# A change to a kernel

A Trainium2 kernel in raw Bass for eight cores. Each change is traced through the code before it is run; then its result is given, and at the end why.

## The inputs

From the reference program:

~~~python
kernel_name = 'mk_conv_seq_d2_conv_nchw64_r2_8c1685'
~~~

The reference program's inputs, by name, type and shape, before any split over the cores:

~~~text
x: float32 [32, 32, 32, 32]
L0_conv_pe_g: float32 [32]
L0_conv_pe_b: float32 [32]
L0_conv_norm1_g: float32 [2, 32]
L0_conv_norm1_b: float32 [2, 32]
L0_conv_qkv_w: float32 [2, 32, 96]
L0_conv_qkv_b: float32 [2, 96]
L0_conv_proj_w: float32 [2, 32, 32]
L0_conv_proj_b: float32 [2, 32]
L0_conv_rpb: float32 [2, 225, 8]
L0_conv_norm2_g: float32 [2, 32]
L0_conv_norm2_b: float32 [2, 32]
L0_conv_fc1_w: float32 [2, 32, 64]
L0_conv_fc1_b: float32 [2, 64]
L0_conv_fc2_w: float32 [2, 64, 32]
L0_conv_fc2_b: float32 [2, 32]
L1_conv_Wg: float32 [16, 32]
L1_conv_bg: float32 [16]
L1_conv_Wz: float32 [32, 16]
L1_conv_bz: float32 [32]
~~~

## The kernel

This version passes the check below. Parts that the changes do not touch are left out, as marked.

~~~python
from contextlib import ExitStack
import numpy as np
import concourse.bass as bass
from concourse import mybir
F32 = mybir.dt.float32
F32R = mybir.dt.float32r
ACT = mybir.ActivationFunctionType
ALU = mybir.AluOpType
AX_X = mybir.AxisListType.X
P = 128
CORES = 8
C, SIDE = 32, 32
QUAD = P // C
IMGS = QUAD
TOK = SIDE * SIDE
WS, SHIFT, NH = 8, 4, 8
HD = C // NH
WTOK = WS * WS
# ... lines 19 to 22 left out
HALF = 512
HALVES = TOK // HALF
# ... lines 25 to 27 left out
def shape_constants():
# ... lines 29 to 63 left out
    cls = np.zeros((P, 2, WTOK), f)
    off = np.zeros((P, 3, WTOK), f)
# ... lines 66 to 80 left out
def beside(cols):
    at, spans = 0, {}
    for name, a in cols.items():
        spans[name] = (at, at + a.shape[1])
# ... lines 85 to 89 left out
def lay_out(w):
# ... lines 91 to 95 left out
        for name, key, at in (("n1g", "norm1_g", 0), ("n1b", "norm1_b", 0), ("n2g", "norm2_g", 0), ("n2b", "norm2_b", 0),
                              ("qb", "qkv_b", 0), ("kb", "qkv_b", C), ("vb", "qkv_b", 2 * C), ("pb", "proj_b", 0),
                              ("f2b", "fc2_b", 0), ("f1b0_", "fc1_b", 0), ("f1b1_", "fc1_b", C)):
# ... lines 99 to 116 left out
    biases = np.stack([by_query, by_key], 1).reshape(2, 2, WTOK, NH * WTOK)
    return *beside(cols), biases
def build(nc, x, consts, spans, weights, places, biases, out):
    ctx = ExitStack()
    with ctx:
        def sb(name, shape, dt=F32, where=ctx):
            return where.enter_context(nc.sbuf_tensor(name, shape, dt))
        def sem(name):
            return ctx.enter_context(nc.semaphore(name))
        ps = ctx.enter_context(nc.psum_tensor("ps", [P, 8, HALF], F32))
        xa = sb("xa", [P, TOK])
        xb = sb("xb", [P, TOK])
        cst = sb("cst", [P, consts.shape[1]])
        def const(name):
            return cst[:, spans[name][0]:spans[name][1]]
        ident, centre = const("ident"), const("centre")
        img4, head8 = const("img4"), const("head8")
        mask = const("mask").rearrange("p (t m) -> p t m", t=3)
        wts = sb("wts", [P, weights.shape[1]])
        def v(name):
            return wts[:, places[name][0]:places[name][1]]
        byq = sb("byq", [P, 2, NH * WTOK])
        byk = sb("byk", [P, 2, NH * WTOK])
        bmq = sb("bmq", [P, 4, NH, WTOK], F32R)
        bst = sb("bst", [P, 2, NH * WTOK], F32R)
        byr = sb("byr", [P, NH * WTOK], F32R)
# ... lines 143 to 166 left out
        ys = sb("ys", [P, 2, HALF])
# ... lines 168 to 171 left out
        sq = sb("sq", [P, HALVES, HALF])
        lnv = sb("lnv", [P, HALVES, HALF])
        rs = sb("rs", [P, HALVES, HALF])
        ge = sb("ge", [P, 2, 2, HALF])
        qm = sb("qm", [P, 2, 4, 2, WTOK], F32R)
        kbx = sb("kbx", [P, 2, 4, NH, WTOK], F32R)
        qx = sb("qx", [P, 2, 2, NH, WTOK])
        keyhot = sb("keyhot", [P, P], F32R)
        cls = sb("cls", [P, P], F32R)
        off = sb("off", [P, 3, WTOK], F32R)
        ind = sb("ind", [P, 4, P], F32R)
        vx = sb("vx", [P, 2, 4, NH, 32])
# ... lines 184 to 187 left out
        mxx = sb("mxx", [P, 2, NH, WTOK], F32R)
        mneg = sb("mneg", [P, 2, 32])
        mrow = sb("mrow", [P, 32])
        ex = sb("ex", [P, 2, 4, HALF])
        e3 = ex[:].rearrange("p b t n -> p (b t) n")
        nd = sb("nd", [P, 2, 4, WTOK])
        lden = sb("lden", [P, 4 * WTOK])
        rden = sb("rden", [P, 2, 4, WTOK])
# ... lines 196 to 206 stand in the diff
            [sem(f"s_{n}{h}") for h in range(HALVES)]
            for n in "cen al sq var ln rstd norm aff f1 gelu half f2 mres".split()]
        (a_hs, a_qk, a_v, a_q32, a_k32, a_qm, a_kb, a_qx, a_vx, a_mx, a_red, a_mt, a_mxx, a_s, a_exp,
         a_pv, a_nd, a_den, a_ld, a_rden, a_ots, a_pr, a_res, a_kbd) = [sem("a_" + n) for n in (
             "hs qk v q32 k32 qm kb qx vx mx red mt mxx s exp pv nd den ld rden ots pr res kbd".split())]
        (n_hi, n_lo, n_mx, n_red, n_m8, n_mt, n_cr, n_g, n_gv, n_s, n_exp, n_pv, n_y, n_z, n_nd, n_rcp, n_tmp,
         n_res, n_zero) = [sem("n_" + n) for n in (
             "hi lo mx red m8 mt cr g gv s exp pv y z nd rcp tmp res zero".split())]
        n_ops = [sem(f"n_ops{i}") for i in range(QUAD)]
        n_c = [sem(f"n_c{u}") for u in range(HALVES * IMGS)]
        n_first = [sem(f"n_first{n}") for n in range(2)]
        n_xq = [sem(f"n_xq{u}") for u in range(HALVES * IMGS)]
        n_out = [sem(f"n_out{n}") for n in range(2)]
# ... lines 220 to 222 left out
        def units(n, body):
            for i in range(n):
                body(i // 2, i % 2, lambda off: 0 <= i + off < n)
        share = const("share")
        def half_cols(t, h):
            return t[:, h * HALF:(h + 1) * HALF]
        def turned(h):
            first = h * HALF + SHIFT * SIDE
            count = min(HALF, TOK - first)
            return [(first, count, 0)] + [(0, HALF - count, count)] * (count < HALF)
        centres = ps[:, 4:8, 0:P]
        spreads = ps[:, 4:8, P:2 * P]
        def quarter(n, h, j):
            return (h * HALF + j * P + (SHIFT * SIDE if n == 4 else 0)) % TOK
        def centred(pe, n, h, src):
            for j in range(QUAD):
                at = quarter(n, h, j)
                for i in range(QUAD):
                    r = slice(C * i, C * i + C)
                    mm = nc.tensor.matmul(centres[C * j:C * j + C, i], centre[r, r], src[r, at:at + P], start=True, stop=True)
            mm.then_inc(s_cen[h], 1)
        def variances(pe, n, h):
            pe.wait_ge(s_sq[h], n + 1)
            for i in range(QUAD):
                for j in range(QUAD):
                    r = slice(C * j, C * j + C)
# ... lines 249 to 258 left out
        def centred_pairs(pe, n, h, src):
            for c in range(2):
                for j in range(QUAD):
                    at = quarter(n, h, j)
                    for i in (2 * c, 2 * c + 1):
                        r = slice(C * i, C * i + C)
                        mm = nc.tensor.matmul(ps[C * j:C * j + C, 2 + i % 2, P * c:P * c + P], centre[r, r], src[r, at:at + P],
# ... lines 266 to 269 left out
        def variances_pairs(pe, n, h):
            pe.wait_ge(s_sq[h], n + 1)
            for c in range(2):
                for i in range(QUAD):
                    for j in (2 * c, 2 * c + 1):
                        r = slice(C * j, C * j + C)
# ... lines 276 to 284 left out
        def logs_pairs(act, n, h):
            act.wait_ge(s_var[h], n + 1)
            nc.scalar.activation(lnv[:, h].rearrange("p (c b t) -> p c b t", c=2, b=2), two_banks(2 * P), ACT.Ln,
                                 bias=const("eps")).then_inc(s_ln[h], 1)
# ... lines 289 to 295 stand in the diff
        def squares(act, n, h):
            act.wait_ge(s_cen[h], n + 1)
            nc.scalar.activation(sq[:, h].rearrange("p (i t) -> p i t", i=QUAD), centres, ACT.Square).then_inc(s_sq[h], 1)
        def logs(act, n, h):
            act.wait_ge(s_var[h], n + 1)
            nc.scalar.activation(lnv[:, h].rearrange("p (j t) -> p j t", j=QUAD), spreads, ACT.Ln,
                                 bias=const("eps")).then_inc(s_ln[h], 1)
        def reciprocals(act, n, h):
            act.wait_ge(s_ln[h], n + 1)
            after(act, s_norm[h], n)
            nc.scalar.activation(rs[:, h], lnv[:, h], ACT.Exp, scale=-0.5).then_inc(s_rstd[h], 1)
# ... lines 307 to 309 left out
        def normalised(dve, n, h, src, dst):
            dve.wait_ge(s_rstd[h], n + 1)
            at = quarter(n, h, 0)
            count = min(HALF, TOK - at)
            for first, to, size in ((at, 0, count), (0, count, HALF - count)):
                if size:
                    o = slice(h * HALF + to, h * HALF + to + size)
# ... lines 317 to 326 stand in the diff
            nc.scalar.add_instruction(mybir.InstLoadActFuncSet(name=nc.get_next_instruction_name(), act_func_set_id=number))
        def hidden(h, f):
            return ps[:, (2, 4)[h] + f, :]
        def folded(blk, h):
            first = 2 if h == 0 or blk == 0 else 6
            return ps[:, first:first + 2, 0:HALF // 2]
        def expand(pe, blk, h):
            pe.wait_ge(s_norm[h], 2 * blk + 3)
            for i in range(QUAD):
                for f in range(2):
                    r, o = slice(C * i, C * i + C), C * ((i + f) % QUAD)
                    at = 3 * C + C * f
                    mm = nc.tensor.matmul(hidden(h, f)[o:o + C], level[r, blk, at:at + C], half_cols(hn, h)[r],
# ... lines 340 to 345 left out
        def contract(pe, blk, h):
            pe.wait_ge(s_gelu[h], 2 * blk + 2)
            for first in range(2):
                for i in range(QUAD):
                    for part in range(2):
                        f = (first + part) % 2
                        g = C * ((i + f) % QUAD)
                        mm = nc.tensor.matmul(folded(blk, h)[C * i:C * i + C, part], v(f"r2{blk}")[g:g + C, C * f:C * f + C],
                                              ge[g:g + C, h, f, part * (HALF // 2):(part + 1) * (HALF // 2)],
                                              start=(first == 0), stop=(first == 1))
                if first == 0:
                    mm.then_inc(s_half[h], 1)
                    pe.wait_ge(s_half[h], blk + 1)
            mm.then_inc(s_f2[h], 1)
        def mlp_residual(dve, blk, h):
            dve.wait_ge(s_f2[h], blk + 1)
            if blk == 1:
                for part in range(2):
                    at = (h * HALF + part * (HALF // 2) + SHIFT * SIDE) % TOK
                    pieces = [(at, 0, min(HALF // 2, TOK - at))]
                    if at + HALF // 2 > TOK:
                        pieces.append((0, TOK - at, at + HALF // 2 - TOK))
                    for first, to, size in pieces:
                        own = xb[:, first:first + size]
                        op = nc.vector.scalar_tensor_tensor(own, folded(blk, h)[:, part, to:to + size], v("f2b1"), own, ALU.add, ALU.add)
                op.then_inc(s_mres[h], 1)
                return
            for part in range(2):
                o = slice(h * HALF + part * (HALF // 2), h * HALF + (part + 1) * (HALF // 2))
                bank, from_rows, to_rows = [t.rearrange("p (y x) -> p y x", x=SIDE) for t in (folded(blk, h)[:, part], xa[:, o], xb[:, o])]
                for x0, x1, tx in ((SHIFT, SIDE, 0), (0, SHIFT, SIDE - SHIFT)):
                    op = nc.vector.scalar_tensor_tensor(to_rows[:, :, tx:tx + x1 - x0], bank[:, :, x0:x1], v("f2b0"),
                                                        from_rows[:, :, x0:x1], ALU.add, ALU.add)
            op.then_inc(s_mres[h], 1)
# ... lines 380 to 409 left out
        def att_tensor(pe, u0, n, mlp, ahead, src):
            blk = u0 // n
            end = u0 + n
            late_tokens = u0 + 2 if blk == 1 else None
            def values(u, b, keyed):
                pe.wait_ge(a_hs, u + 1)
                pe.wait_ge(a_k32, keyed)
                after(pe, a_vx, u)
                if u == end - 1:
# ... lines 419 to 421 left out
            def queries_keys(u, b):
                pe.wait_ge(a_hs, u + 1)
# ... lines 424 to 426 left out
                after(pe, a_res, u - 3 if u == end - 1 else u - 4)
# ... lines 428 to 430 left out
            def max_scores(u, b, at):
                t = TILES[at]
                if at == 0:
# ... lines 434 to 439 stand in the diff
                        pe.wait_ge(a_kbd, blk + 1)
                after(pe, a_red, 4 * u + at - 1)
                nc.tensor.matmul(ps[:, 2 + at % 2, :], qm[:, b, t].rearrange("p j n -> p (j n)"),
                                 kbx[:, b, t].rearrange("p h m -> p (h m)"), start=True, stop=True).then_inc(a_mx, 1)
            def exp_scores(u, b, within):
# ... lines 445 to 447 left out
                for w in range(2):
                    for i in range(IMGS):
                        r = slice(C * i, C * i + C)
# ... lines 451 to 454 left out
                for i in range(IMGS):
                    o = ps[:, EXP_BANKS[i], :]
                    nc.tensor.matmul(o, keyhot[:], bst[:, blk], start=False, stop=False)
                    if kind is not None:
                        nc.tensor.matmul(o, cls[:], off[:, kind].unsqueeze(1).broadcast_to([P, NH, WTOK]),
# ... lines 460 to 478 left out
            def denominators(u, b):
                pe.wait_ge(a_nd, u + 1)
                nc.tensor.matmul(pdn, const("shift"), nd[:, b].rearrange("p i n -> p (i n)"),
                                 start=True, stop=True).then_inc(a_den, 1)
            def project(u, b, valued):
                pe.wait_ge(a_ots, u + 1)
                pe.wait_ge(a_vx, valued)
                if not last_of_block(u):
                    after(pe, a_res, u)
                for w in range(2):
                    for i in range(IMGS):
                        mm = nc.tensor.matmul(ppr(u)[C * i:C * i + C, w, :], wp[:, blk, w, :], ots[:, b, i, :],
                                              start=True, stop=True)
                mm.then_inc(a_pr, 1)
            def first_half_norm(part):
                if part == 0:
                    pe.wait_ge(a_res, u0 + n // 2)
                    pe.wait_ge(a_mxx, end - 1)
# ... lines 497 to 499 left out
            def second_half_norm(part):
                if part == 0:
                    pe.wait_ge(s_mres[1], 1)
                    centred_pairs(pe, 3, 1, xb)
                else:
                    variances_pairs(pe, 3, 1)
# ... lines 506 to 513 stand in the diff
            max_scores(u0, 0, 2)
            max_scores(u0, 0, 3)
            queries_keys(u0 + 1, 1)
            ahead(2)
            for u in range(u0, end):
                b = u % 2
                late = u >= end - 3
                waiting = late_tokens is not None and u == u0
                if u == end - 2:
                    exp_scores(u, b, first_half_norm)
                elif waiting:
                    exp_scores(u, b, second_half_norm)
                else:
                    exp_scores(u, b, lambda part: None)
                if late:
# ... lines 529 to 535 stand in the diff
                    pe.wait_ge(s_ln[0], mlp + 1)
                if waiting:
                    pe.wait_ge(s_ln[1], 4)
                max_scores(u + 1, 1 - b, 0)
                max_scores(u + 1, 1 - b, 1)
# ... lines 541 to 546 stand in the diff
                max_scores(u + 1, 1 - b, 3)
                if blk == 0 and u == u0:
                    pe.wait_ge(s_fold, FOLDED)
                sums(u, b)
                if waiting:
                    queries_keys(u + 2, b)
                if u - 2 >= u0 and not late:
                    project(u - 2, b, min(u + 2, end))
# ... lines 555 to 567 stand in the diff
        def att_scalar(act, u0, n, mlp, ahead):
            blk = u0 // n
            end = u0 + n
# ... lines 571 to 581 left out
            def max_queries(u, b):
                act.wait_ge(a_q32, u + 1)
                after(act, a_mx, 4 * u - 4)
                for a in range(2):
                    for j in range(2):
                        r = slice(64 * a + C * j, 64 * a + C * j + C)
                        op = nc.scalar.activation(pairs(qm, b, a)[r, :, j], q32[r, b], ACT.Copy)
# ... lines 589 to 593 left out
            def values(u, b):
# ... lines 595 to 598 left out
                for w in range(2):
                    r = slice(64 * w, 64 * w + 64)
                    for e in range(2):
                        at = 8 * e + HD * w
                        op = nc.scalar.activation(
                            vx[r, b].rearrange("p i (g e) c -> p i g e c", e=2)[:, :, :, e, at:at + HD],
                            pvv[r, :, :, e], ACT.Copy)
                op.then_inc(a_vx, 1)
            def sums_copy(u, b):
                act.wait_ge(a_pv, u + 1)
                after(act, a_ots, u - 1)
                nc.scalar.activation(nd[:, b].rearrange("p i n -> p (i n)"), po, ACT.Copy).then_inc(a_nd, 1)
# ... lines 611 to 630 left out
            for u in range(u0, end):
                b = u % 2
                waiting = blk == 1 and u == u0
                if u == end - 2:
# ... lines 635 to 637 left out
                for i in range(IMGS):
                    if i == 2 and u == end - 2:
# ... lines 640 to 643 left out
                if u == end - 2:
# ... lines 645 to 647 left out
                if u + 2 < end and not waiting:
# ... lines 649 to 651 left out
                if u + 1 < end:
                    values(u + 1, 1 - b)
                if u + 2 < end and not waiting:
                    max_queries(u + 2, b)
# ... lines 656 to 661 stand in the diff
                if u == end - 2:
                    for f in range(2):
                        gelu(act, blk, 0, f)
# ... lines 665 to 667 left out
            invert_sums(end - 1, 1)
            if blk == 0:
                deviations(act, 3, 0)
        def att_vector(dve, u0, n, tokens, mlp, ahead):
            rows = tokens[:].rearrange("p (y x) -> p y x", x=SIDE)
            blk = u0 // n
            end = u0 + n
            def spread(u, b):
                dve.wait_ge(a_q32, u + 1)
                after(dve, a_s, 4 * u - 4)
                nc.vector.tensor_tensor(
                    qx[:, b], q32[:, b].unsqueeze(2).broadcast_to([P, 2, NH, WTOK]),
                    head8.unsqueeze(1).unsqueeze(3).broadcast_to([P, 2, NH, WTOK]), ALU.mult).then_inc(a_qx, 1)
            def first_keys(u):
                dve.wait_ge(a_k32, u + 1)
                after(dve, a_mx, 4 * u)
                r = slice(64, P)
                for w in range(2):
                    op = nc.vector.scalar_tensor_tensor(
                        pairs(kbx, 0, 1)[r, w], pk[r, w].unsqueeze(1).broadcast_to([64, NH, WTOK]), fold(blk, 1)[r],
                        head8[r].unsqueeze(2).broadcast_to([64, NH, WTOK]), ALU.add, ALU.mult)
                op.then_inc(a_kbd, 1)
            def first_queries(u):
                after(dve, a_s, 4 * u - 4)
                for w in range(2):
                    op = nc.vector.scalar_tensor_tensor(
                        qx[:, 0, w], pq[:, w].unsqueeze(1).broadcast_to([P, NH, WTOK]), fold(blk, 0),
                        head8.unsqueeze(2).broadcast_to([P, NH, WTOK]), ALU.add, ALU.mult)
                op.then_inc(a_qx, 1)
            def maxima(u, b, at):
                t = TILES[at]
                dve.wait_ge(a_mx, 4 * u + at + 1)
                nc.vector.tensor_reduce(mneg[:, b, NH * t:NH * t + NH],
                                        ps[:, 2 + at % 2, :].rearrange("p (h m) -> p h m", h=NH), AX_X, ALU.max,
                                        negate=True).then_inc(a_red, 1)
            def max_spread(u, b):
# ... lines 704 to 707 left out
                nc.vector.tensor_tensor(mxx[:, b].rearrange("p h (s n) -> p (h s) n", s=2),
                                        turned_rows(u).unsqueeze(1).broadcast_to([P, 2 * NH, 32]),
                                        const("hsel").unsqueeze(2).broadcast_to([P, 2 * NH, 32]),
                                        ALU.mult).then_inc(a_mxx, 1)
            def residual(u):
                it, b = divmod(u - u0, 2)
                dve.wait_ge(a_pr, u + 1)
                for w in range(2):
                    window = ppr(u)[:, w, :].rearrange("p (r s) -> p r s", s=WS)
                    for r, count, y in strip(blk, it):
                        at = rows[:, y:y + count, 16 * b + 8 * w:16 * b + 8 * w + 8]
                        op = nc.vector.scalar_tensor_tensor(at, window[:, r:r + count], fold(blk, 3), at,
                                                            ALU.add, ALU.add)
                op.then_inc(a_res, 1)
# ... lines 722 to 724 left out
            for at in range(4):
                maxima(u0, 0, at)
            max_spread(u0, 0)
# ... lines 728 to 733 stand in the diff
                    spread(u + 1, 1 - b)
                if u >= end - 3:
                    residual(u - 2)
                if u + 1 < end:
                    for at in range(4):
                        if u == end - 2 and at == 3:
                            normalised(dve, mlp, 0, tokens, hn)
                        maxima(u + 1, 1 - b, at)
# ... lines 742 to 756 stand in the diff
            def stage(u, it, keyed):
                pool.wait_ge(s_norm[half_of(blk, u)], norm + 1)
                pool.wait_ge(a_kb, keyed)
# ... lines 760 to 767 left out
                op.then_inc(a_hs, 1)
            def spread(u, b, staged):
                pool.wait_ge(a_k32, u + 1)
                after(pool, a_mx, 4 * u - 4)
                pool.wait_ge(a_hs, staged)
                after(pool, a_ots, u - 3)
                for a in range(1 if u == u0 else 2):
                    r = slice(64 * a, 64 * a + 64)
                    nc.gpsimd.tensor_tensor(
                        pairs(kbx, b, a)[r], k32[r, b].unsqueeze(2).broadcast_to([64, 2, NH, WTOK]),
                        head8[r].unsqueeze(1).unsqueeze(3).broadcast_to([64, 2, NH, WTOK]), ALU.mult)\
                        .then_inc(a_kb, 2 if u == u0 else 1)
            def normalise(u, b, spreads):
# ... lines 781 to 783 left out
                nc.gpsimd.tensor_tensor(ots[:, b], nd[:, b], rden[:, b], ALU.mult).then_inc(a_ots, 1)
# ... lines 785 to 809 left out
        def pool_settle(pool, op):
            pool_steps[0] += 1
            op.then_inc(p_set, 1)
            pool.wait_ge(p_set, pool_steps[0])
        def pfold(blk):
            return ps[:, 3, 64 * blk:64 * blk + 64]
        def fold_product(blk, to, w, vector):
            for i in range(QUAD):
                mm = nc.tensor.matmul(pfold(blk)[C * i:C * i + C, to:to + 1], w, vector, start=True, stop=True)
# ... lines 819 to 821 left out
        def fold_tensor(blk):
            nc.tensor.matmul(pfold(blk)[:, 16:16 + C], const("sel")[0:C, :], v(f"rp{blk}")[0:C, :], start=True, stop=True)
            for c in range(3):
                fold_product(blk, c, v(f"rq{blk}")[0:C, c * C:(c + 1) * C], v(f"n1b{blk}")[0:C])
            for f in range(2):
                mm = fold_product(blk, 4 + f, v(f"r1{blk}")[0:C, f * C:(f + 1) * C], v(f"n2b{blk}")[0:C])
            mm.then_inc(s_foldmm, 1)
# ... lines 829 to 834 left out
        def fold_vector(dve, blk):
            dve.wait_ge(s_foldmm, 2)
            for j in range(2):
                nc.vector.tensor_scalar(wp[:, blk, j, :], pfold(blk)[:, 16:16 + C], const("jsel")[:, j:j + 1], None, ALU.mult)
            nc.vector.tensor_scalar(fold(blk, 0), pfold(blk)[:, 0:1], v(f"qb{blk}"), SCALE, ALU.add, ALU.mult)
# ... lines 840 to 845 left out
        def weights_pool(pool, blk):
            own = img4.unsqueeze(2).broadcast_to([P, QUAD, C])
            pool.wait_ge(s_level, blk + 1)
            for n, w in enumerate((wq, wk, wv)):
                op = nc.gpsimd.tensor_tensor(w[:, blk], level[:, blk, C * n:C * n + C].unsqueeze(1).broadcast_to([P, QUAD, C]),
                                             own, ALU.mult)
            op.then_inc(s_wset, 1)
        def gains(pool, blk):
            g = gained[:, blk]
            nc.gpsimd.tensor_scalar(g[:, 0:C], v(f"rq{blk}")[:, 0:C], v(f"n1g{blk}"), SCALE, ALU.mult, ALU.mult)
            nc.gpsimd.tensor_scalar(g[:, C:3 * C], v(f"rq{blk}")[:, C:3 * C], v(f"n1g{blk}"), 0.0, ALU.mult, ALU.add)
            nc.gpsimd.tensor_scalar(g[:, 3 * C:], v(f"r1{blk}"), v(f"n2g{blk}"), 0.0, ALU.mult, ALU.add).then_inc(s_gain, 1)
        def plevel(blk):
            return ps[:, 1, 256 * blk:256 * blk + 3 * C + HID]
        def level_tensor(pe):
            pe.wait_ge(s_gain, 2)
            for blk in range(2):
                mm = nc.tensor.matmul(plevel(blk), centre, gained[:, blk], start=True, stop=True)
            mm.then_inc(s_lvl, 1)
        def level_copies(act):
            act.wait_ge(s_lvl, 1)
            for blk in range(2):
                nc.scalar.activation(level[:, blk], plevel(blk), ACT.Copy).then_inc(s_level, 1)
# ... lines 869 to 876 left out
        def attention_onehots(dve):
            settle(dve, nc.vector.memset(qm[:].rearrange("p b t x n -> p (b t x n)").bitcast(F32), 0.0))
            dve.wait_ge(s_const, CONST_LOADED)
            nc.vector.tensor_copy(keyhot[:], const("onehot"))
            for a in range(2):
                other = slice(64 - 64 * a, 128 - 64 * a)
                one = const("onehot")[other].unsqueeze(1).broadcast_to([64, 4, 2 * WTOK])
                op = nc.vector.tensor_copy(
                    qm[other].rearrange("p b (w a) x n -> p (b w) a (x n)", a=2)[:, :, a], one)
            op.then_inc(s_onehot, 1)
        def bias_masked(kind):
            to, plain = bmq[:, kind], byq[:, 1].rearrange("p (h m) -> p h m", h=NH)
            if kind == 3:
# ... lines 890 to 912 stand in the diff
                to = kbx[other].rearrange("p b (w a) h m -> p b a w (h m)", a=2)[:, b, a, ws]
                biases_of = bmq[other, kind].rearrange("p h m -> p (h m)").unsqueeze(1)\
                    .broadcast_to([64, ws.stop - ws.start, NH * WTOK])
                sp.dma_start(to.bitcast(F32), biases_of.bitcast(F32)).then_inc(s_biask[b], 16)
        def value_weights(pool):
            pool_settle(pool, nc.gpsimd.tensor_tensor(wg1[:], v("wg"), const("gone"), ALU.add))
            pool_settle(pool, nc.gpsimd.tensor_copy(wghi[:], wg1[:]))
            pool_settle(pool, nc.gpsimd.tensor_tensor(wglo[:], wg1[:], wghi[:].bitcast(F32), ALU.subtract))
            gp = const("gpart")
            nc.gpsimd.tensor_scalar(wgt[:], wghi[:].bitcast(F32), gp[:, 0:1], 0.0, ALU.mult, ALU.add)
            pool_settle(pool, nc.gpsimd.tensor_scalar(wgu[:], wglo[:].bitcast(F32), gp[:, 1:2], 0.0, ALU.mult, ALU.add))
            nc.gpsimd.tensor_tensor(gw[:], wgt[:], wgu[:], ALU.add).then_inc(s_gw, 1)
        def split(dve, h):
            dve.wait_ge(s_mres[h], 2)
            for first, count, to in turned(h):
                at = h * HALF + to
                op = nc.vector.tensor_copy(hi4[:, at:at + count], xb[:, first:first + count])
            op.then_inc(n_hi, 1)
            dve.wait_ge(n_hi, h + 1)
            for first, count, to in turned(h):
                at = h * HALF + to
                op = nc.vector.tensor_tensor(lo4[:, at:at + count], xb[:, first:first + count],
                                             hi4[:, at:at + count].bitcast(F32), ALU.subtract)
            op.then_inc(n_lo, 1)
# ... lines 937 to 944 left out
        py = ps[:, 6, :]
# ... lines 946 to 955 left out
        def scores(out, lhs, rhs, i, nb, h):
            return nc.tensor.matmul(out, lhs[:, i, nb * P:(nb + 1) * P], rhs[:, i, h * HALF:(h + 1) * HALF],
                                    start=True, stop=True)
        def first_operands(copy, h, which, signal):
            at = slice(h * HALF, (h + 1) * HALF)
            for dst, n, part in which:
                op = copy(dst[C * n:C * n + C, 0, at], part[0:C, at].bitcast(F32))
            op.then_inc(signal, 1)
        def nl_tensor(pe):
# ... lines 965 to 975 left out
            def max_rows(u):
# ... lines 977 to 980 left out
                nc.tensor.transpose(pm, m8[:, u % 2, :], ident).then_inc(n_mt, 1)
# ... lines 982 to 1038 left out
        def nl_vector(dve):
# ... lines 1040 to 1059 left out
            def finish_last(u):
# ... lines 1061 to 1065 left out
                nc.vector.tensor_tensor(tmp[:, u % 2, :], pnum, rcp[:, u % 2, :], ALU.mult).then_inc(n_tmp, 1)
# ... lines 1067 to 1070 left out
            def rest():
# ... lines 1072 to 1075 left out
                for step in range(AHEAD - 1, STEPS):
                    if step < SCORES:
                        maxima(step)
                    for part in range(2):
                        if (u := one_of(step - LEAD - FINISH_AT - 1 - 2 * part, BLOCKS, PARTS - 1)) is not None:
                            invert_sums(u, part)
                finish_last(PARTS - 1)
            return maxima, rest
        def nl_scalar(act):
            def shift_rows(u):
                act.wait_ge(n_mt, u + 1)
                nc.scalar.activation(cr[:, u % 2, :], pm, ACT.Copy).then_inc(n_cr, 1)
            def copy_values(i):
                act.wait_ge(n_g, i + 1)
                after(act, n_pv, 4 * (i - 1))
                nc.scalar.activation(gv[:, i % 2], pg, ACT.Copy).then_inc(n_gv, 1)
            def copy_sums(u):
                act.wait_ge(n_pv, 2 * u + 2)
                after(act, n_z, u - 1)
                nc.scalar.activation(ys[:, u % 2, :], py, ACT.Copy).then_inc(n_y, 1)
            def copy_result(u):
                act.wait_ge(n_z, u + 1)
                after(act, n_tmp, u - 1)
                nc.scalar.activation(nd2[:, u % 2, :], ps[:, 7, 0:2 * P], ACT.Copy).then_inc(n_nd, 1)
            act.wait_ge(n_hi, 2)
            for part in ((rop, 0, hi4), (rop, 1, hi4)), ((lop, 0, hi4),):
                first_operands(lambda out, at: nc.scalar.activation(out, at, ACT.Copy), 1, part, n_first[1])
# ... lines 1103 to 1116 left out
        def nl_pool(pool):
            def finish(u):
                pool.wait_ge(n_rcp, 2 * u + 2)
                after(pool, n_res, u - 1)
                nc.gpsimd.tensor_tensor(tmp[:, u % 2, :], nd2[:, u % 2, 0:P], rcp[:, u % 2, :], ALU.mult).then_inc(n_tmp, 1)
# ... lines 1122 to 1129 left out
        def image_rows(u, q):
            return ((u % 2) * HALF // SIDE + ROWS * q + SHIFT) % SIDE
        def nl_sync(sp):
            def operands(i, at=slice(0, TOK)):
                r = slice(C * i, C * i + C)
                for dst, parts in ((lop, (hi4, lo4, hi4)), (rop, (hi4, hi4, lo4))):
                    for n, part in enumerate(parts):
                        sp.dma_start(dst[C * n:C * n + C, i, at].bitcast(F32), part[r, at].bitcast(F32)).then_inc(n_ops[i], 16)
            def shift_row(u):
                sp.wait_ge(n_cr, u + 1)
                h = u % 2
                sp.dma_start(rop[P - 1:P, u // 2, h * HALF:(h + 1) * HALF].bitcast(F32), cr[:, u % 2, :].bitcast(F32))\
                    .then_inc(n_c[u], 16)
            def beside(u):
                i = u // 2
                for q in range(QUAD):
                    y = image_rows(u, q)
                    sp.dma_start(xq[C * q:C * q + C, u, :], xb[C * i:C * i + C, y * SIDE:y * SIDE + P]).then_inc(n_xq[u], 16)
            def store(u):
                sp.wait_ge(n_res, u + 1)
                for q in range(QUAD):
                    y = image_rows(u, q)
                    sp.dma_start(out[u // 2, :, y:y + ROWS, :], res[C * q:C * q + C, u % 2]).then_inc(n_out[u % 2], 16)
            sp.wait_ge(n_lo, 1)
            operands(0, slice(0, HALF))
            for i in range(IMGS - 1):
                beside(2 * i)
            sp.wait_ge(n_lo, 2)
# ... lines 1158 to 1164 left out
            for u in range(PARTS):
                if u + 3 < PARTS:
                    shift_row(u + 3)
                if u < IMGS:
                    beside(2 * u + 1)
# ... lines 1170 to 1176 stand in the diff
        @block.sync
# ... lines 1178 to 1190 stand in the diff
            bias_rows(sp, 1, slice(0, 1), PLAIN)
            bias_rows(sp, 1, slice(1, 2), RIGHT)
            sp.wait_ge(p_mask, 4)
            sp.wait_ge(a_mx, 4 * (TOTAL - 3))
            bias_rows(sp, 0, slice(0, 2), BELOW)
            sp.wait_ge(a_mx, 4 * (TOTAL - 2))
            bias_rows(sp, 1, slice(0, 1), BELOW)
            bias_rows(sp, 1, slice(1, 2), BOTH)
            nl_sync(sp)
            for n in range(2):
                sp.wait_ge(n_out[n], 16 * QUAD * PARTS // 2)
        @block.gpsimd
        def _(pool):
            pool_settle(pool, attention_zeros(pool))
            pool.wait_ge(s_const, CONST_LOADED)
            pool.wait_ge(s_wts, 16)
# ... lines 1207 to 1209 left out
            pool.wait_ge(s_rest, 16)
            weights_pool(pool, 0)
            def between(u):
                if u == 2:
                    pool.wait_ge(a_kb, 2 * (u + 3))
                    weights_pool(pool, 1)
                    pool.wait_ge(s_wset, 2)
# ... lines 1217 to 1222 stand in the diff
                for n, kind in enumerate(((PLAIN, RIGHT), (BELOW, BOTH))[u - (UNITS0 - 2)]):
                    bias_masked(kind).then_inc(p_mask, 1)
                    pool.wait_ge(p_mask, 2 * (u - (UNITS0 - 2)) + n + 1)
# ... lines 1226 to 1228 left out
            pool.wait_ge(s_gw, 1)
            def rows_beside(u):
                tile, i = ((lop, 1.0), (rop, 0.0))[u % 2], u // 2
                if i < IMGS:
                    pool.wait_ge(a_kb, 2 * min(UNITS0 + u + 3, 2 * UNITS0))
                    pool.wait_ge(a_hs, min(UNITS0 + u + 4, 2 * UNITS0))
# ... lines 1235 to 1237 left out
            att_pool(pool, UNITS0, UNITS0, xa, 3, rows_beside)
            nl_pool(pool)
        @block.tensor
        def _(pe):
            pe.wait_ge(s_const, CONST_LOADED)
            keep_clock(1, 2)
            pe.wait_ge(s_x[0], 16)
            centred(pe, 0, 0, xa)
            keep_clock(1, 1)
            variances(pe, 0, 0)
            centred_aligned(pe, 0)
            pe.wait_ge(s_x[1], 16)
# ... lines 1250 to 1263 stand in the diff
            centred_aligned(pe, 1)
            pe.wait_ge(s_level, 2)
            pe.wait_ge(s_wset, 1)
            def first_scores(step):
                if step == 0:
                    pe.wait_ge(s_aff[1], 1)
                    pe.wait_ge(s_ln[1], 1)
# ... lines 1271 to 1276 stand in the diff
                else:
                    pe.wait_ge(s_ind, 1)
                    pe.wait_ge(s_bst, 1)
                    pe.wait_ge(s_ln[1], 2)
            att_tensor(pe, 0, UNITS0, 2, first_scores, xa)
            pe.wait_ge(a_res, UNITS0)
            pe.wait_ge(s_ln[0], 4)
            centred(pe, 2, 1, xa)
            pe.wait_ge(s_wset, 2)
# ... lines 1286 to 1302 stand in the diff
            pe.wait_ge(s_gw, 1)
            max_scores_ahead, rest = nl_tensor(pe)
            for m in range(AHEAD - 1):
                max_scores_ahead(m)
            contract(pe, 1, 1)
            max_scores_ahead(AHEAD - 1)
            keep_clock(3, 10)
            rest()
        @block.scalar
        def _(act):
            x_q = x.rearrange("i c h w -> (i c) (h w)")
            for h in range(HALVES):
                act.dma_start(half_cols(xa, h), x_q[:, h * HALF:(h + 1) * HALF]).then_inc(s_x[h], 16)
            for r in range(2):
                act.dma_start(byq[64 * r:64 * r + 64, 0], biases[0, 0]).then_inc(s_bq0, 16)
# ... lines 1318 to 1321 left out
            squares(act, 0, 1)
            level_copies(act)
            squares(act, 1, 0)
# ... lines 1325 to 1339 stand in the diff
            def second_half(step):
                if step == 0:
                    deviations(act, 2, 1)
# ... lines 1343 to 1358 left out
        def _(dve):
            attention_onehots(dve)
            dve.wait_ge(s_wts, 16)
            embedded(dve, 0)
            dve.wait_ge(s_rest, 16)
            for blk in range(2):
# ... lines 1365 to 1371 stand in the diff
                    for blk in range(2):
                        fold_last(dve, blk)
            att_vector(dve, 0, UNITS0, xa, 2, first_folds)
            normalised(dve, 3, 0, xb, xa)
            def second_half(step):
                if step == 0:
                    normalised(dve, 2, 1, xa, hn)
                elif step == 1:
                    mlp_residual(dve, 0, 1)
                else:
                    normalised(dve, 3, 1, xb, xa)
# ... lines 1383 to 1387 left out
            mlp_residual(dve, 1, 1)
            rest()
def kernel(**inputs):
# ... lines 1391 to 1393 left out
    consts, spans = shape_constants()
# ... lines 1395 to 1401 left out
    constants = give("shape_constants", consts)
    named = {name[len("L0_conv_"):]: np.asarray(a) for name, a in inputs.items() if name != "x"}
    columns, places, biases = lay_out(named)
    weights = give("weights_dram", columns)
    biases = give("biases_dram", biases)
    out = nc.dram_tensor("out_dram", [IMGS, C, SIDE, SIDE], F32, kind="ExternalOutput").ap()
    build(nc, x, constants, spans, weights, places, biases, out)
# ... lines 1409 to 1411 left out
~~~

## The check

Each version is built for the chip and then run in the instruction-level simulator with its race detector on. The run must end, and the outputs must be finite and agree with the reference within bounds. A version can fail by a data race, a semaphore race, a deadlock, NaN or inf, wrong values, a read of memory that it has not written, or a refusal by the build. The simulator fills memory that was never written with NaN and refuses most reads of bytes that still belong to an earlier tile.

## Change 1, to the kernel above

~~~diff
--- before.py
+++ after.py
@@ -196,11 +196,12 @@
         ots = sb("ots", [P, 2, 4, WTOK])
         s_const = sem("s_const")
         s_x = [sem(f"s_x{h}") for h in range(HALVES)]
-        s_wts, s_rest, s_bm, s_biask = (
-            sem("s_wts"), sem("s_rest"), sem("s_bm"), [sem(f"s_biask{b}") for b in range(2)])
-        p_set, p_mask, s_onehot, s_ind, s_gw, s_bq0, s_bk0 = [sem(n) for n in (
-            "p_set", "p_mask", "s_onehot", "s_ind", "s_gw", "s_bq0", "s_bk0")]
-        s_byk, s_byhi, s_bst = sem("s_byk"), sem("s_byhi"), sem("s_bst")
+        s_wts, s_rest, s_late, s_bm, s_biask = (
+            sem("s_wts"), sem("s_rest"), sem("s_late"), sem("s_bm"), [sem(f"s_biask{b}") for b in range(2)])
+        p_set, p_mask, s_onehot, s_ind, s_gw, s_bq0 = [sem(n) for n in (
+            "p_set", "p_mask", "s_onehot", "s_ind", "s_gw", "s_bq0")]
+        s_byk, s_bk0 = [[sem(f"{n}{b}") for b in range(2)] for n in ("s_byk", "s_bk0")]
+        s_byhi, s_bst = sem("s_byhi"), sem("s_bst")
         s_foldmm, s_fold, s_set, s_pair = sem("s_foldmm"), sem("s_fold"), sem("s_set"), sem("s_pair")
         s_wset, s_gain, s_lvl, s_level, s_byr = [sem(n) for n in "s_wset s_gain s_lvl s_level s_byr".split()]
         (s_cen, s_al, s_sq, s_var, s_ln, s_rstd, s_norm, s_aff, s_f1, s_gelu, s_half, s_f2, s_mres) = [
@@ -289,7 +290,9 @@
         def aligned(h):
             return ps[:, 2 + h, :]
         def centred_aligned(pe, h):
-            nc.tensor.matmul(aligned(h), centre, half_cols(xa, h), start=True, stop=True).then_inc(s_al[h], 1)
+            for part in range(2):
+                at = slice(part * (HALF // 2), (part + 1) * (HALF // 2))
+                nc.tensor.matmul(aligned(h)[:, at], centre, half_cols(xa, h)[:, at], start=True, stop=True).then_inc(s_al[h], 1)
         def keep_clock(bank, n):
             for _ in range(n):
                 nc.tensor.matmul(ps[:, bank, 0:P], centre, centre, start=True, stop=True)
@@ -317,10 +320,13 @@
                     op = nc.vector.tensor_tensor(dst[:, o], src[:, first:first + size], rs[:, h, to:to + size], ALU.mult)
             op.then_inc(s_norm[h], 1)
         def embedded(dve, h):
-            dve.wait_ge(s_al[h], 1)
             dve.wait_ge(s_rstd[h], 1)
-            nc.vector.scalar_tensor_tensor(half_cols(xa, h), aligned(h), v("pe_g"), rs[:, h], ALU.mult, ALU.mult)\
-                .then_inc(s_norm[h], 1)
+            for part in range(2):
+                at = slice(part * (HALF // 2), (part + 1) * (HALF // 2))
+                dve.wait_ge(s_al[h], part + 1)
+                op = nc.vector.scalar_tensor_tensor(half_cols(xa, h)[:, at], aligned(h)[:, at], v("pe_g"), rs[:, h, at],
+                                                    ALU.mult, ALU.mult)
+            op.then_inc(s_norm[h], 1)
             dve.wait_ge(s_norm[h], 1)
             nc.vector.tensor_scalar(half_cols(xa, h), half_cols(xa, h), v("pe_b"), None, ALU.add).then_inc(s_aff[h], 1)
         def table(number):
@@ -434,6 +440,8 @@
                     pe.wait_ge(a_qm, u + 1)
                     pe.wait_ge(a_kb, 2 * u + 1)
                     after(pe, s_biask[b], bias_query_loads(u))
+                if at == 0 and u < 2:
+                    pe.wait_ge(s_bk0[b], 32)
                 if at == 2:
                     pe.wait_ge(a_kb, 2 * u + 2)
                     if u == u0:
@@ -506,8 +514,6 @@
             values(u0, 0, u0)
             queries_keys(u0, 0)
             ahead(0)
-            if blk == 0:
-                pe.wait_ge(s_bk0, 64)
             max_scores(u0, 0, 0)
             max_scores(u0, 0, 1)
             ahead(1)
@@ -529,7 +535,8 @@
                     project(u - 2, b, u + 1)
                 if u == end - 1:
                     denominators(u - 1, 1 - b)
-                    contract(pe, blk, 0)
+                    if blk == 0:
+                        contract(pe, blk, 0)
                     sums(u, b)
                     break
                 if u == end - 2:
@@ -541,6 +548,8 @@
                 if u + 2 < end and not waiting:
                     queries_keys(u + 2, b)
                 max_scores(u + 1, 1 - b, 2)
+                if u == 1:
+                    pe.wait_ge(s_late, 16)
                 if u > u0:
                     denominators(u - 1, 1 - b)
                 values(u + 1, 1 - b, u + 2 if waiting else min(u + 3, end))
@@ -555,13 +564,15 @@
                 if u == end - 2:
                     pe.wait_ge(a_red, 4 * end)
                     expand(pe, blk, 0)
+            project(end - 2, 0, end)
             if blk == 0:
                 pe.wait_ge(s_mres[0], 1)
                 centred(pe, 3, 0, xb)
             denominators(end - 1, 1)
             if blk == 0:
                 variances(pe, 3, 0)
-            project(end - 2, 0, end)
+            else:
+                contract(pe, blk, 0)
             project(end - 1, 1, end)
             if blk == 0:
                 keep_clock(3, 2)
@@ -656,6 +667,11 @@
                 if u == end - 2:
                     table(GELU)
                 sums_copy(u, b)
+                if u == 2:
+                    bias_high(act, 1)
+                    act.wait_ge(s_late, 16)
+                    nc.scalar.activation(cls[:], const("cls"), ACT.Copy)
+                    nc.scalar.activation(off[:], const("off").rearrange("p (t n) -> p t n", t=3), ACT.Copy)
                 if waiting:
                     staged(u + 2, b)
                     max_queries(u + 2, b)
@@ -728,6 +744,8 @@
             ahead(1)
             for u in range(u0, end):
                 b = u % 2
+                if u == 3:
+                    bias_low(dve, 1)
                 if u0 <= u - 3 and u < end - 2:
                     residual(u - 3)
                 if u + 1 < end:
@@ -742,15 +760,17 @@
                         if u == u0 and at == 0:
                             ahead(2)
                     max_spread(u + 1, 1 - b)
-            mlp_residual(dve, blk, 0)
-            if blk == 1:
-                split(dve, 0)
+            if blk == 0:
+                mlp_residual(dve, blk, 0)
+            residual(end - 2)
             dve.wait_ge(a_rden, end)
             dve.wait_ge(a_nd, end)
             dve.wait_ge(a_ots, end - 1)
             nc.vector.tensor_tensor(ots[:, 1], nd[:, 1], rden[:, 1], ALU.mult).then_inc(a_ots, 1)
-            residual(end - 2)
             residual(end - 1)
+            if blk == 1:
+                mlp_residual(dve, blk, 0)
+                split(dve, 0)
         def att_pool(pool, u0, n, normed, norm, between):
             rows = normed[:].rearrange("p (y x) -> p y x", x=SIDE)
             blk = u0 // n
@@ -890,23 +910,21 @@
                 return nc.gpsimd.tensor_copy(to, plain)
             return nc.gpsimd.tensor_tensor(
                 to, plain, mask[:, kind].unsqueeze(1).broadcast_to([P, NH, WTOK]), ALU.add)
-        def bias_high(act):
-            act.wait_ge(s_byk, 64)
-            nc.scalar.activation(bst[:], byk[:], ACT.Copy).then_inc(s_byhi, 1)
-        def bias_low(dve):
-            dve.wait_ge(s_byhi, 1)
-            nc.vector.tensor_tensor(bst[64:P], byk[64:P], bst[64:P].bitcast(F32), ALU.subtract).then_inc(s_bst, 1)
+        def bias_high(act, blk):
+            act.wait_ge(s_byk[blk], 32)
+            nc.scalar.activation(bst[:, blk], byk[:, blk], ACT.Copy).then_inc(s_byhi, 1)
+        def bias_low(dve, blk):
+            dve.wait_ge(s_byhi, blk + 1)
+            nc.vector.tensor_tensor(bst[64:P, blk], byk[64:P, blk], bst[64:P, blk].bitcast(F32), ALU.subtract).then_inc(s_bst, 1)
         def bias_by_query(pool):
             pool.wait_ge(s_bq0, 32)
             nc.gpsimd.tensor_copy(byr[:], byq[:, 0]).then_inc(s_byr, 1)
-        def bias_rows_plain(sp):
-            sp.wait_ge(s_byr, 1)
+        def bias_rows_plain(sp, b):
             for a in range(2):
                 other = slice(64 - 64 * a, 128 - 64 * a)
-                for b in range(2):
-                    to = kbx[other].rearrange("p b (w a) h m -> p b a w (h m)", a=2)[:, b, a]
-                    sp.dma_start(to.bitcast(F32), byr[other].unsqueeze(1).broadcast_to([64, 2, NH * WTOK]).bitcast(F32))\
-                        .then_inc(s_bk0, 16)
+                to = kbx[other].rearrange("p b (w a) h m -> p b a w (h m)", a=2)[:, b, a]
+                sp.dma_start(to.bitcast(F32), byr[other].unsqueeze(1).broadcast_to([64, 2, NH * WTOK]).bitcast(F32))\
+                    .then_inc(s_bk0[b], 16)
         def bias_rows(sp, b, ws, kind):
             for a in range(2):
                 other = slice(64 - 64 * a, 128 - 64 * a)
@@ -1170,7 +1188,7 @@
                 store(u)
         block = ctx.enter_context(nc.Block())
         TOTAL = 2 * UNITS0
-        FIRST_CONSTS = spans["img4"][0]
+        FIRST_CONSTS, LATE_CONSTS = spans["img4"][0], spans["ident"][0]
         CONST_LOADED = 16
         RIGHT, BELOW, BOTH, PLAIN = range(4)
         FOLDED = 4
@@ -1178,13 +1196,18 @@
         def _(sp):
             sp.dma_start(cst[:, 0:FIRST_CONSTS], consts[:, 0:FIRST_CONSTS]).then_inc(s_const, 16)
             sp.dma_start(wts[:], weights).then_inc(s_wts, 16)
-            sp.dma_start(cst[:, FIRST_CONSTS:], consts[:, FIRST_CONSTS:]).then_inc(s_rest, 16)
-            for n in range(2):
-                for r in range(2):
-                    sp.dma_start(byk[64 * r:64 * r + 64, n], biases[n, 1]).then_inc(s_byk, 16)
+            sp.dma_start(cst[:, FIRST_CONSTS:LATE_CONSTS], consts[:, FIRST_CONSTS:LATE_CONSTS]).then_inc(s_rest, 16)
+            for r in range(2):
+                sp.dma_start(byk[64 * r:64 * r + 64, 0], biases[0, 1]).then_inc(s_byk[0], 16)
+            sp.wait_ge(s_byr, 1)
+            bias_rows_plain(sp, 0)
+            sp.wait_ge(a_hs, 1)
+            bias_rows_plain(sp, 1)
+            sp.dma_start(cst[:, LATE_CONSTS:], consts[:, LATE_CONSTS:]).then_inc(s_late, 16)
+            for r in range(2):
+                sp.dma_start(byk[64 * r:64 * r + 64, 1], biases[1, 1]).then_inc(s_byk[1], 16)
             for r in range(2):
                 sp.dma_start(byq[64 * r:64 * r + 64, 1], biases[1, 0]).then_inc(s_bm, 16)
-            bias_rows_plain(sp)
             sp.wait_ge(p_mask, 2)
             sp.wait_ge(a_mx, 4 * UNITS0)
             bias_rows(sp, 0, slice(0, 2), PLAIN)
@@ -1217,6 +1240,7 @@
                 if u < UNITS0 - 2:
                     return
                 pool.wait_ge(s_bm, 32)
+                pool.wait_ge(s_late, 16)
                 pool.wait_ge(a_kb, 2 * UNITS0)
                 pool.wait_ge(a_hs, UNITS0)
                 pool.wait_ge(a_ots, u - 1)
@@ -1250,14 +1274,13 @@
             pe.wait_ge(s_ln[0], 1)
             centred(pe, 0, 1, xa)
             level_tensor(pe)
-            pe.wait_ge(s_rest, 16)
-            for blk in range(2):
-                fold_tensor(blk)
             pe.wait_ge(s_aff[0], 1)
             pe.wait_ge(s_sq[1], 1)
             centred(pe, 1, 0, xa)
-            keep_clock(2, 1)
+            pe.wait_ge(s_rest, 16)
+            fold_tensor(0)
             variances(pe, 1, 0)
+            fold_tensor(1)
             pe.wait_ge(s_ln[0], 2)
             variances(pe, 0, 1)
             pe.wait_ge(s_fold, 2)
@@ -1271,6 +1294,7 @@
                     centred(pe, 1, 1, xa)
                     for blk in range(2):
                         fold_values(pe, blk)
+                    keep_clock(2, 6)
                     pe.wait_ge(s_onehot, 1)
                 elif step == 1:
                     variances(pe, 1, 1)
@@ -1286,17 +1310,22 @@
             def second_half(step):
                 if step == 0:
                     variances(pe, 2, 1)
-                    keep_clock(3, 3)
+                    keep_clock(1, 12)
                 elif step == 1:
                     pe.wait_ge(s_ln[1], 3)
+                    keep_clock(1, 4)
                     expand(pe, 0, 1)
                 else:
+                    keep_clock(1, 6)
                     pe.wait_ge(a_mxx, UNITS0 + 1)
                     contract(pe, 0, 1)
+                    pe.wait_ge(s_bst, 2)
             att_tensor(pe, UNITS0, UNITS0, 4, second_half, xb)
             pe.wait_ge(a_res, 2 * UNITS0)
             centred(pe, 4, 1, xb)
+            keep_clock(0, 2)
             variances(pe, 4, 1)
+            keep_clock(0, 8)
             pe.wait_ge(s_ln[1], 5)
             expand(pe, 1, 1)
             pe.wait_ge(n_zero, 2 * IMGS)
@@ -1325,15 +1354,14 @@
             deviations(act, 1, 0)
             deviations(act, 0, 1)
             act.wait_ge(s_rest, 16)
-            bias_high(act)
+            bias_high(act, 0)
             nc.scalar.activation(ind[:], const("ind").rearrange("p (t n) -> p t n", t=4), ACT.Copy).then_inc(s_ind, 1)
             act.wait_ge(s_fold, 1)
             act.wait_ge(s_onehot, 1)
             def first_constants(step):
                 if step == 0:
                     squares(act, 1, 1)
-                    nc.scalar.activation(cls[:], const("cls"), ACT.Copy)
-                    nc.scalar.activation(off[:], const("off").rearrange("p (t n) -> p t n", t=3), ACT.Copy)
+                else:
                     deviations(act, 1, 1)
             att_scalar(act, 0, UNITS0, 2, first_constants)
             squares(act, 2, 1)
@@ -1365,7 +1393,7 @@
                 fold_vector(dve, blk)
             normalised(dve, 1, 0, xa, xb)
             embedded(dve, 1)
-            bias_low(dve)
+            bias_low(dve, 0)
             def first_folds(step):
                 if step == 1:
                     normalised(dve, 1, 1, xa, xb)
~~~

### Trace

1. Hunks in order.
 - Semaphores: `s_late` is added; `s_byk` and `s_bk0` become pairs.
 - `centred_aligned`: one 512-column matmul becomes two of 256 columns, each incrementing `s_al[h]`, in bank 2+h.
 - `embedded`: two DVE ops, part p after `s_al[h] >= p+1`.
 - `max_scores`: waits `s_bk0[b] >= 32` for u < 2.
 - `att_tensor`: `contract(1, 0)` moves to the tail, `project(end - 2)` moves earlier, and PE waits on `s_late` at u == 1.
 - `att_scalar`: at u == 2, `bias_high(act, 1)`, `cls` and `off`.
 - `att_vector`: `bias_low(dve, 1)` at u == 3; tail reordered.
 - Bias helpers split per block and per buffer.
 - Sync: constants in three loads, biases reordered.
 - Pool: waits on `s_late`. PE: folds moved, more `keep_clock` in banks 0, 1 and 2, and a wait on `s_bst >= 2`.

2. Do the `s_bk0` counts match? `bias_rows_plain(sp, b)` makes two DMAs of 16 on `s_bk0[b]`, giving 32. PE waits for 32 on each buffer, for u = 0 and u = 1. The second call sits behind `sp.wait_ge(a_hs, 1)`, which Pool's first `stage` gives after the first normalisation. That stage uses nothing from buffer 1 of `kbx`, so no cycle forms. The full total is awaited each time, so engine completions cannot mix.

3. Does `bst` for block 1 arrive, and can it deadlock? `s_byk[1]` receives 2 x 16 = 32, and ACT waits for 32 at u == 2 after `sums_copy(2)`. DVE waits on `s_byhi >= 2` at the top of u = 3. ACT's `sums_copy(2)` needs PE `sums(2)`, which follows `max_scores(3, ...)`, served by DVE maxima during its u = 2 trip. It also follows `values(3, 1, 5)`, whose `a_k32 >= 5` would have to come from ACT's work on unit 4 before `sums_copy(2)`; those ACT lines are left out. No printed line of DVE's trip 3 feeds it. In block 1, PE takes `pe.wait_ge(s_bst, 2)` in step 2, before the loop's first `exp_scores`. In block 0, the writes to `bst[:, 1]` do not meet the reads of `bst[:, 0]`.

4. Late constants. `shift` is first read by `denominators(0)` at u = 1, directly after `pe.wait_ge(s_late, 16)`. `cls` and `off` are copied after ACT's own `s_late` wait, and the masks after Pool's. The order of names inside `shape_constants` is left out, so whether `hsel` or `sel` lies before `ident` cannot be settled from the print.

5. Tail of block 0. PE: `project(end-2)`, then `s_mres[0]`, `centred(3,0)`, `denominators(end-1)`, `variances`, `project(end-1)`. DVE: `mlp_residual`, `residual(end-2)`, then the `ots` product. `mlp_residual` needs `contract(0,0)`, issued earlier, and `residual(end-2)` needs the project that PE now issues first. The `rden` needed for the product comes after `denominators(end-1)`, which waits on nothing later in DVE. The order is live.

6. Tail of block 1. DVE does `residual(end-1)` and only then `mlp_residual(1, 0)`. PE passes `a_res >= 2*UNITS0` and runs `centred(4, 1, xb)`, possibly beside that in-place write of `xb`. The addresses: `quarter(4, 1, j)` = 640, 768, 896, 0, so 640..1023 and 0..127 are read. `mlp_residual(1, 0)` writes 128..383 and 384..639. They are disjoint. Its reads are in banks 2 and 3, while `centres` are in banks 4 to 7 and `keep_clock(0, ...)` is in bank 0. No printed access collides.

7. `keep_clock(1, 12)` in `second_half(0)` follows `queries_keys` and `values` of u0. Which banks hold `pq`, `pk` and `pvv` is left out. The existing waits (`values` on `a_k32`, `project` on `a_vx`) suggest those share one bank with `ppr`, and that `po` and `pdn` share another, idle here. This stays unproved by print, with no contradiction found. `keep_clock(2, 6)` writes bank 2 after `s_aff[1] >= 1`. DVE computes `embedded(0)` before that, so the bank is free.

8. Moved folds: `fold_tensor(0)` writes bank 3 after `s_rest`, and `fold_tensor(1)` after `variances(1, 0)`. `fold_vector` waits `s_foldmm >= 2` for both blocks, so DVE reads bank 3 only when PE has finished with it. `pe.wait_ge(s_fold, 2)` then precedes `centred_aligned(pe, 1)` into bank 3. The whole bank is handed over in both directions.

9. `embedded` against the split matmul: does that whole-bank hand-over survive? `aligned(h)` is `ps[:, 2 + h, :]`, 512 fp32 = 2 KiB, one bank. Part 0 is columns 0..255 and part 1 is 256..511 of the same bank, across all four quadrants. After the first matmul `s_al[h]` = 1. DVE passes `dve.wait_ge(s_al[h], 1)` and reads `aligned(h)[:, 0:256]`. PE's second matmul, writing columns 256..511 on the same 128 partitions, waits on nothing from DVE and DVE on nothing from it. The Trainium skill's page "PSUM — Partial Sum Buffer" says a PE write and a VectorE read in one bank and quadrant at the same time collide even on disjoint columns.

10. Could `s_rstd[h]` close it? For h = 0 it follows `variances(0, 0)`, issued on PE before `centred_aligned(0)`. ACT's logarithm and exponential probably outlast the matmuls, but that is time, not an ordering wait. For h = 1, `s_rstd[1]` follows `variances(0, 1)`, also before the alignment. PE starts the two matmuls after `s_fold >= 2`, while DVE proceeds through `normalised(1, 0)` to `embedded(1)`, so its read of part 0 can meet the write of part 1. The old single increment ordered the whole bank; now only part 1's own read is ordered after `s_al[h] >= 2`.

11. In-place hazard: DVE writes `xa` columns of part 0 while PE may read part 1 columns of `xa` as moving data. These are disjoint, and part 0's matmul has finished when `s_al` = 1. The bank remains the only clash there. `op.then_inc(s_norm[h], 1)` after the second op leaves the count at 1, and DVE's queue is in order.

12. Weighing. Bias counts, late loads and tail order close on printed lines as far as visible. The open fault is bank 2+h: a DVE read of columns 0..255 and a PE write of columns 256..511 with no wait between them, for both halves and most exposed at h = 1. It occurs in the prologue, before anything else doubtful. The forecast is a PSUM bank conflict reported as a race. The remaining doubt is whether the detector judges by bank or only by overlapping bytes.

Verdict before the run: it fails with a data race (chance of passing: 34 in 100).

### Result

The version failed with a data race.

~~~text
PsumBankConflict: PSUM bank conflict (core 0): DVE READ(ps) and the earlier PE WRITE(ps) both use PSUM bank 2, partitions 0-31, and nothing orders them: the earlier instruction is PE instruction #37 and engine DVE is only synchronized with PE instructions through #36.
Prior Instruction I-636 :  PE Matmult out=[dt.float32@ps_set+1280:[[4096, 128], [1, 256]]] in=[dt.float32@xa_set+256:[[1024, 128], [1, 256]], dt.float32@cst_set:[[1793, 128], [1, 128]]] start_tensor_calc=True stop_tensor_calc=True tile_size=(128, 128) tile_position=(0, 0)  update:S[s_al0]++1
Current Instruction I-4189 : DVE TensorScalarPtr wait:S[s_al0]>=1 out=[dt.float32@xa_set:[[1024, 128], [1, 256]]] in=[dt.float32@ps_set+1024:[[4096, 128], [1, 256]], dt.float32@wts_set:[[600, 128], [1, 1]], dt.float32@rs_set:[[1024, 128], [1, 256]]] op0=AluOpType.mult reverse0=False op1=AluOpType.mult reverse1=False apply_transpose=False is_tensor_scalar_addr=False is_scalar_tensor_tensor=True is_tensor_tensor_scan=False negate_second_output=False 
~~~

## Trying a fix

Step 9 found this. PE #37 is the part 1 matmul of `centred_aligned(pe, 0)`, at `ps_set+1280`; DVE's I-4189 waits only `s_al0` >= 1, so it knows PE through #36 while reading `ps_set+1024` in bank 2. Both parts must be counted first; `embedded(dve, 1)` shares the line.

~~~diff
--- before.py
+++ after.py
@@ -322,7 +322,7 @@
         def embedded(dve, h):
             dve.wait_ge(s_rstd[h], 1)
+            dve.wait_ge(s_al[h], 2)
             for part in range(2):
                 at = slice(part * (HALF // 2), (part + 1) * (HALF // 2))
-                dve.wait_ge(s_al[h], part + 1)
                 op = nc.vector.scalar_tensor_tensor(half_cols(xa, h)[:, at], aligned(h)[:, at], v("pe_g"), rs[:, h, at],
                                                     ALU.mult, ALU.mult)
~~~

Each `s_al[h]` gains exactly two counts, so waiting for 2 cannot hang, and it orders both DVE reads after both matmuls in banks 2 and 3. PE waits on nothing from `embedded(dve, h)` between its two matmuls, so no cycle arises. The split on both engines stays. The remaining risk is a second fault hidden by this early one: the banks of `keep_clock(1, 12)`, the constants before `ident`, or the reordered tails, all resting partly on left-out lines. Chance of passing: 80 in 100.

The patched version passed the check.

The run confirms that waiting for both `s_al[h]` counts orders the bank for the race detector; the patched version was not run on a chip. The patch cures the fault and keeps both two-part loops. It gives up the overlap of DVE's part 0 read with PE's part 1 matmul, which was itself the fault. One line mends both halves, and no other printed place shows the slip. The forecast's remaining doubts, partly resting on left-out lines, brought no failure.

## Why change 1 failed

The rule is the one the Trainium skill's page "PSUM — Partial Sum Buffer" gives: accesses by two engines are kept apart by bank and quadrant, not by bytes. Before the change, one matmul filled the bank with one increment, and DVE's wait for that increment stood before its only read, so the whole write came first.

On a chip the page reports `PSUM_COLLISION`, mostly wrong read data and status 1004 when such accesses overlap. For h = 0 the two ACT steps behind `s_rstd[0]` probably outlast the matmul. For h = 1 `s_rstd[1]` may be ready earlier, so DVE could start as part 1 is written. Neither timing was run, but the hazard is real.

The trace in hindsight. The forecast was right. Step 9 decided it, and step 10 correctly refused to count the `s_rstd` delay as ordering. The message names h = 0; step 10's h = 1 case, which step 12 calls "most exposed", is sound reasoning but was not reported by a run. The message closes step 12's doubt whether the detector judges by bank or by bytes: by bank. Steps 3, 4 and 7 rested partly on left-out lines, for ACT's work on unit 4, for the constant order and for the banks behind `keep_clock(1, 12)`. The patched version keeps those parts and passes, so they are settled for the simulator only. The trace named no second fault, and none showed.

To carry over. When one PSUM-filling matmul is split into column parts that signal separately, check whether another engine's read of an early part can meet the write of a later part in the same bank and quadrant. Disjoint columns and a per-part count do not order it.
